# Mixture-of-experts feed-forward layers around a selective state-space scan

A Trainium2 kernel in raw Bass, and a series of changes to it. Each change is traced through the code, then its result is given.

The kernel takes 1024 token rows in two halves of 512 and runs four segments of 17 tiles: eight for the two shared experts, five whole tiles for experts 0 to 4, and four mixed tiles built from 32-row groups. The vector engine computes each token's two expert choices and their destination rows; the gpsimd queue scatters the normalised rows into `xg_dram[s % 2]`, and after the experts have run it gathers their outputs from `yg_dram[s % 2]`. The sync queue moves tiles between these buffers and SBUF, the tensor engine does the matmuls and transposes in PSUM, and the scalar and vector engines evacuate them. A state-space scan of each half is interleaved with the tiles of the following segment. Every engine walks the same list `SCHEDULE`, and hand-placed semaphores order the engines and their DMAs.

## The inputs

The reference program's inputs, by name, type and shape:

~~~text
L0_attn_x: float32 [4, 256, 256]
L0_attn_A_log: float32 [256, 16]
L0_attn_D: float32 [256]
L0_attn_W_xproj: float32 [288, 256]
L0_ffn_w_router: float32 [8, 256]
L0_ffn_wg: float32 [8, 640, 256]
L0_ffn_wu: float32 [8, 640, 256]
L0_ffn_wd: float32 [8, 256, 640]
L0_ffn_sg: float32 [2, 640, 256]
L0_ffn_su: float32 [2, 640, 256]
L0_ffn_sd: float32 [2, 256, 640]
~~~

## The kernel

This version passes the check below. Parts that the changes do not touch are left out, as marked.

~~~python
import concourse.bass as bass
from concourse import mybir
from contextlib import ExitStack
P = 128
B, L, H = 4, 256, 256
N = 16
E, I, NSH = 8, 640, 2
HALF = 512
TT = HALF // P
KC = H // P
IC = I // P
GU = 2 * I
NE = E + NSH
XE = H + 2 * N
WHOLE = 5
GROUP = 32
MIXED = [(5, 5, 5), (0, 0, 2), (1, 1, 3), (6, 6, 7)]
MT = len(MIXED)
STATIC0 = WHOLE * P
FREE0 = STATIC0 + MT * 3 * GROUP
OWN = [g for tile in MIXED for g in tile]
ROOM = [(P if e < WHOLE else 0) + GROUP * OWN.count(e) for e in range(E)]
GROUPS_MAX = 30
OVER_MAX = GROUPS_MAX - MT
ROWS = -(-(FREE0 + GROUPS_MAX * GROUP + P - GROUP) // P) * P
CLEARED = ROWS // P
OVER_ROW = FREE0 + MT * GROUP
OVER_CLEARED = (ROWS - OVER_ROW) // P
STEPS = 16
FILL = 12
BASE = [P * e if e < WHOLE else STATIC0 + GROUP * OWN.index(e) for e in range(E)]
STEP = [STATIC0 + GROUP * OWN.index(e) - P - P * e if e < WHOLE and e in OWN else 0 for e in range(E)]
OVER = [FREE0 - ROOM[e] - BASE[e] - STEP[e] for e in range(E)]
SHARED = [[("shared", E + k, t) for t in range(TT)] for k in range(NSH)]
ROUTED = [("whole", e, e) for e in range(WHOLE)] + [("mixed", None, m) for m in range(MT)]
ORDERS = [SHARED[0] + SHARED[1][:2] + ROUTED + SHARED[1][2:],
          SHARED[0] + SHARED[1][:1] + ROUTED + SHARED[1][1:],
          SHARED[0] + SHARED[1][:2] + ROUTED + SHARED[1][2:],
          SHARED[0] + ROUTED + SHARED[1]]
SEGS = len(ORDERS)
SEG_TILES = len(ORDERS[0])
TILES = SEGS * SEG_TILES
LIST = [tile for order in ORDERS for tile in order]
DIRECT = [set(range(TT + 2)), {0, 1}, {0, 1}, {j for j in range(SEG_TILES) if ORDERS[3][j][0] == "shared"}]
def kind_of(n):
    return LIST[n][0]
def expert_of(n):
    return LIST[n][1]
def index_of(n):
    return LIST[n][2]
def routed(n):
    return kind_of(n) != "shared"
def segment(n):
    return n // SEG_TILES
def first_routed(s):
    return s * SEG_TILES + [t[0] for t in ORDERS[s]].index("whole")
def last_routed(s):
    return s * SEG_TILES + max(j for j, t in enumerate(ORDERS[s]) if t[0] == "mixed")
def loaded(n):
    return n % SEG_TILES not in DIRECT[segment(n)]
def turned(n):
    return sum(1 for m in range(n + 1) if loaded(m))
# ... lines 63 to 65 left out
def mixed_upto(n):
    return sum(1 for m in range(n + 1) if kind_of(m) == "mixed")
def moves(n, q, which):
    return sum(2 if kind_of(m) == "mixed" else 1 for m in range(n + 1) if m % 2 == q and which(m))
# ... lines 70 to 75 left out
def slot_loads(h, m):
    return h * len(range(m % SLOTS, N, SLOTS)) + m // SLOTS + 1
HALVES = KC * N
PER_TILE = 3
SLOTS = 3
S1, S2, S3 = SEG_TILES, 2 * SEG_TILES, 3 * SEG_TILES
SCHEDULE = [
# ... lines 83 to 107 left out
NORM = {key: k for k, key in enumerate(x[1:] for x in SCHEDULE if x[0] == "N1")}
def build(nc, x_in, alog_in, d_in, wx_in, wr_in, wg_in, wu_in, wd_in, sg_in, su_in, sd_in,
# ... lines 110 to 112 left out
    ALU = mybir.AluOpType
    ACT = mybir.ActivationFunctionType
    AX = mybir.AxisListType
    xg_dram = [nc.dram_tensor(f"xg_rows{s}", [TT * P + ROWS, H], fp32, kind="Internal").ap() for s in range(2)]
    yg_dram = [nc.dram_tensor(f"yg_rows{s}", [ROWS, H], fp32, kind="Internal").ap() for s in range(2)]
    bc_dram = nc.dram_tensor("bc_rows", [2, 2 * N, HALF], fp32, kind="Internal").ap()
    ctx = ExitStack()
    with ctx:
        def sb(name, shape, dt=fp32):
            return ctx.enter_context(nc.sbuf_tensor(name, shape, dt))
        def sem(name):
            return ctx.enter_context(nc.semaphore(name))
# ... lines 125 to 189 left out
        ps = ctx.enter_context(nc.psum_tensor("ps", [P, 8 * 512], fp32))
        def gup(p):
            return ps[:, p * 1536:p * 1536 + GU]
        def outp(p):
            return ps[:, p * 1536 + 1280:(p + 1) * 1536]
# ... lines 195 to 198 left out
        def hidden_turned(p):
            return ps[:, p * 1536:p * 1536 + I]
        def rows_turned(p):
            return ps[:, p * 1536 + 768:p * 1536 + 1024]
        s_cst = sem("s_cst")
        s_par = sem("s_par")
        s_xin = sem("s_xin")
        s_xin2 = sem("s_xin2")
        s_w = [[sem(f"s_w{e}_{k}") for k in range(3)] for e in range(NE)]
        s_zero = sem("s_zero")
        s_clr = [sem(f"s_clr{s}") for s in range(3)]
        s_ones = sem("s_ones")
        s_rows = [sem(f"s_rows{s}") for s in range(SEGS)]
        s_alog = sem("s_alog")
        s_aneg = sem("s_aneg")
        s_a = sem("s_a")
        s_rkc = sem("s_rkc")
        s_ach = sem("s_ach")
        s_dch = sem("s_dch")
        s_var = sem("s_var")
# ... lines 219 to 267 left out
        N_CST = 6
        N_SC = 2 * TT * 16
        EARLY = (E + 1, 0)
        LATE = {3: (1, 2), 4: (3, 4), 5: (5,), 6: (6,), 7: (7,)}
        def weights_of(e):
            g, u, d, k = (wg_in, wu_in, wd_in, e) if e < E else (sg_in, su_in, sd_in, e - E)
            return ((w_gu4[:, e, :, 0:I], g[k]), (w_gu4[:, e, :, I:GU], u[k]), (w_dn4[:, e, :, :], d[k]))
        block = ctx.enter_context(nc.Block())
        @block.sync
        def _(sp):
            sp.dma_start(xres[:, 0:TT, :], x_in[0:HALF, :].rearrange("(t p) h -> p t h", p=P)).then_inc(s_xin, 16)
            for dst, src in ((ident[:, :], ident_in), (wr[:, :, :], wr_in), (keys[:, :, :], keys_in),
                             (upper[:, :], upper_in), (slots[:, :], slots_in), (plan[:, :], plan_in)):
                sp.dma_start(dst, src).then_inc(s_cst, 16)
            for k, (dst, src) in enumerate(weights_of(E)):
                sp.dma_start(dst, src).then_inc(s_w[E][k], 16)
            sp.wait_ge(s_zero, 1)
            sp.dma_start(xg_dram[0][TT * P:TT * P + CLEARED * P, :].rearrange("(p a) h -> p a h", p=P),
                         zeros.rearrange("p (a h) -> p a h", a=1).to_broadcast([P, CLEARED, H])
                         ).then_inc(s_clr[0], 16)
            for dst, src in ((aneg[:, :], alog_in), (dpar[:, :], d_in), (wx[:, :, :], wx_in)):
                sp.dma_start(dst, src).then_inc(s_par, 16)
            sp.dma_start(xres[:, TT:, :], x_in[HALF:, :].rearrange("(t p) h -> p t h", p=P)).then_inc(s_xin2, 16)
            def load_weights(e):
                for k, (dst, src) in enumerate(weights_of(e)):
                    sp.dma_start(dst, src).then_inc(s_w[e][k], 16)
            def load_rows(n):
                q, m, rows = n % 2, index_of(n), xg_dram[segment(n) % 2]
                if kind_of(n) == "mixed":
                    a, b = TT * P + FREE0 + m * GROUP, TT * P + STATIC0 + m * 3 * GROUP
                    sp.dma_start(xg[0:GROUP, q, :], rows[a:a + GROUP, :]).then_inc(s_xg[q], 16)
                    sp.dma_start(xg[GROUP:P, q, :], rows[b:b + 3 * GROUP, :]).then_inc(s_xg[q], 16)
                else:
                    a = m * P if kind_of(n) == "shared" else (TT + m) * P
                    sp.dma_start(xg[:, q, :], rows[a:a + P, :]).then_inc(s_xg[q], 16)
            def store_rows(n):
# ... lines 304 to 307 left out
                if kind_of(n) == "mixed":
                    a, b = FREE0 + m * GROUP, STATIC0 + m * 3 * GROUP
                    sp.dma_start(rows[a:a + GROUP, :], ob[0:GROUP, q, :]).then_inc(s_y[q], 16)
                    sp.dma_start(rows[b:b + 3 * GROUP, :], ob[GROUP:P, q, :]).then_inc(s_y[q], 16)
                else:
                    sp.dma_start(rows[m * P:(m + 1) * P, :], ob[:, q, :]).then_inc(s_y[q], 16)
# ... lines 314 to 324 left out
            def body(n):
                near = n + 4 < TILES and segment(n + 4) == segment(n)
                if near:
                    fetch_rows(n + 4)
                if routed(n):
                    store_rows(n)
                if not near:
                    fetch_rows(n + 4)
            def load_bc(h, m):
                sp.dma_start(bcs[m % SLOTS], bc_dram[h].rearrange("(c m) t -> m c t", c=2)[m:m + 1]
                             .to_broadcast([P, 2, HALF])).then_inc(s_bcl[m % SLOTS], 16)
            def states(first, n, part, h):
                for g in half_states(first, n, part):
# ... lines 338 to 341 left out
            for step in SCHEDULE:
# ... lines 343 to 345 left out
                        load_weights(e)
                elif kind == "tiles":
                    for n in range(step[1], step[2]):
                        body(n)
                elif kind == "second":
                    body(step[1])
                elif kind == "scan":
                    first, last, h = step[1:]
                    sp.wait_ge(s_bcd[h], 16)
                    for s in range(2):
                        sp.wait_ge(s_clr[s], 16)
                    sp.wait_ge(s_clr[2], 32)
                    for m in range(SLOTS):
                        if m == SLOTS - 1:
                            sp.wait_ge(s_rows[1 + h], 16)
                            sp.wait_ge(s_sc[1 + h], N_SC)
                        load_bc(h, m)
                    for n in range(first, last):
                        states(first, n, 0, h)
                        body(n)
                        states(first, n, 1, h)
# ... lines 367 to 399 left out
        def _(pe):
            held = []
            def banks_free():
                for semaphore, value in held:
                    pe.wait_ge(semaphore, value)
            def weights_in(e, k):
                pe.wait_ge(s_w[e][k], 16)
# ... lines 407 to 428 left out
            def gate_up(n, free, c0, c1):
                return gate_up_mixed(n, free, c0 * P, c1 * P) if kind_of(n) == "mixed" else gate_up_fixed(n, c0, c1)
# ... lines 431 to 436 left out
            def down_mixed(n, free):
# ... lines 438 to 447 left out
                return ins
            def turn_rows(rows, dst):
                for k in range(KC):
                    last = nc.tensor.transpose(dst[:, k * P:(k + 1) * P], rows[:, k * P:(k + 1) * P], ident[:, :])
                return last
            def turn_hidden(h, dst):
                for c in range(IC):
                    ins = nc.tensor.transpose(dst[:, c * P:(c + 1) * P], h[:, c * P:(c + 1) * P], ident[:, :])
                return ins
            def free_expert(s, group):
                return pe.value_load(table[0:1, bass.ds(s % 2 * GROUPS_MAX + group, 1)], min_val=0, max_val=E - 1)
            def first_use(n, k):
                if n >= SEG_TILES:
                    return
                if kind_of(n) == "mixed":
                    if index_of(n) == 0:
                        for e in range(E):
                            weights_in(e, k)
                elif kind_of(n) == "whole" or index_of(n) == 0:
                    weights_in(expert_of(n), k)
            free = {}
            def rows_of(n):
                if n + 2 < TILES and loaded(n + 2):
                    pe.wait_ge(s_xg[n % 2], 16 * moves(n + 2, n % 2, loaded))
                    turn_rows(xg[:, n % 2, :], rows_turned(n % 2)).then_inc(s_tr, 1)
            def rest_of_gate_up(n):
                if n < TILES:
                    if n > 1:
                        pe.wait_ge(s_ev, n - 1)
                    gate_up(n, free[n], 8, 2 * IC).then_inc(s_up, 1)
            def turn_logits(s):
                pe.wait_ge(s_lgc, s + 1)
                nc.tensor.transpose(bank6[:, P:2 * P], turned_logits, ident[:, :]).then_inc(s_lg, 1)
                held[:] = [(s_neg, s + 1)]
            def first(n, router=None):
                q = n % 2
                if n + 1 < TILES:
                    first_use(n + 1, 0)
                    first_use(n + 1, 1)
                    if loaded(n + 1):
                        pe.wait_ge(s_xtc, turned(n + 1))
                    free[n + 1] = free_expert(segment(n + 1), index_of(n + 1)) if kind_of(n + 1) == "mixed" else None
                    gate_up(n + 1, free[n + 1], 0, 4)
                if router is not None:
                    turn_logits(router)
                if kind_of(n) == "mixed":
                    pe.wait_ge(s_h, n + 1)
                    turn_hidden(hb[:, q, :], hidden_turned(q)).then_inc(s_tr6, 1)
                    rows_of(n)
                if n + 1 < TILES:
                    gate_up(n + 1, free[n + 1], 4, 8).then_inc(s_gate, 1)
                rest_of_gate_up(n + 1)
            def second(n):
                first_use(n, 2)
                if kind_of(n) == "mixed":
                    pe.wait_ge(s_ht, mixed_upto(n))
                    down_mixed(n, free[n]).then_inc(s_dn, 1)
                else:
                    pe.wait_ge(s_h, n + 1)
                    rows_of(n)
                    down_fixed(n).then_inc(s_dn, 1)
            def body(n):
                first(n)
                second(n)
# ... lines 512 to 553 left out
            for step in SCHEDULE:
# ... lines 555 to 610 left out
                elif kind == "Y":
# ... lines 612 to 614 left out
                    for t in range(TT):
# ... lines 616 to 618 left out
                        if t % 2 == 1:
                            last.then_inc(s_yt, 1)
                    held[:] = [(s_yadd, h + 1)]
                elif kind in ("tiles", "scan"):
# ... lines 623 to 633 left out
        def _(act):
            chain = [0]
            def link(ins):
                chain[0] += 1
                ins.then_inc(s_ach, 1)
                act.wait_ge(s_ach, chain[0])
            def tanh(n):
                p = n % 2
                act.wait_ge(s_gate, n + 1)
                nc.scalar.activation(hb[:, p, :], gup(p)[:, 0:I], ACT.Tanh, scale=0.5).then_inc(s_tanh, 1)
            def first(n):
                q = n % 2
                if kind_of(n) == "mixed":
                    act.wait_ge(s_tr6, mixed_upto(n))
                    if n + 2 < TILES:
                        act.wait_ge(s_tr, turned(n + 2))
                    nc.scalar.activation(hb[:, q, :], hidden_turned(q), ACT.Copy).then_inc(s_ht, 1)
                if n + 1 < TILES:
                    if n > 0:
                        act.wait_ge(s_dn, n)
                    tanh(n + 1)
            def second(n):
                q = n % 2
                if n + 2 < TILES and loaded(n + 2):
                    act.wait_ge(s_tr, turned(n + 2))
                    nc.scalar.activation(xt[:, q, :, :].rearrange("p k m -> p (k m)"), rows_turned(q),
                                         ACT.Copy).then_inc(s_xtc, 1)
                if routed(n):
                    act.wait_ge(s_dn, n + 1)
                    before = moves(n - 1, q, routed)
                    if before:
                        act.wait_ge(s_y[q], 16 * before)
                    nc.scalar.activation(ob[:, q, :], outp(q), ACT.Copy).then_inc(s_ev, 1)
            def clear(dst, count, done):
                act.dma_start(dst.rearrange("(p a) h -> p a h", p=P),
                              zeros.rearrange("p (a h) -> p a h", a=1).to_broadcast([P, count, H])).then_inc(done, 16)
            def send_late(n):
                for e in LATE.get(n, ()):
                    for k, (dst, src) in enumerate(weights_of(e)):
                        act.dma_start(dst, src).then_inc(s_w[e][k], 16)
                if n == 9:
                    act.wait_ge(s_zero, 1)
                    clear(xg_dram[1][TT * P:TT * P + CLEARED * P, :], CLEARED, s_clr[1])
                if n == 10:
                    for k in range(2):
                        clear(yg_dram[k][OVER_ROW:, :], OVER_CLEARED, s_clr[2])
            def body(n):
                first(n)
                second(n)
                send_late(n)
            def overflow(s):
                o = s_o[s]
                q = last_ahead_of_overflow(s) % 2
                act.wait_ge(s_pos, s + 1)
                more = act.value_load(limit[0:1, s:s + 1], min_val=0, max_val=OVER_MAX)
                with act.If(more > 0):
                    act.wait_ge(s_clr[2], 32)
                    with act.Fori(0, OVER_MAX) as i:
                        with act.If(more > i):
                            act.wait_ge(o["otr"], i + 1)
                            nc.scalar.activation(xt_o.rearrange("p k m -> p (k m)"), rows_turned(q),
                                                 ACT.Copy).then_inc(o["oxt"], 1)
                            act.wait_ge(o["ogu"], i + 1)
                            nc.scalar.activation(hb_o, gup(q)[:, 0:I], ACT.Tanh, scale=0.5).then_inc(o["otanh"], 1)
                            act.wait_ge(o["ohp"], i + 1)
                            nc.scalar.activation(hb_o, hidden_turned(q), ACT.Copy).then_inc(o["oht"], 1)
# ... lines 700 to 712 left out
            def states(first, n, part, h):
                for g in half_states(first, n, part):
# ... lines 715 to 726 left out
                    nc.scalar.activation(bank[:, :, 1:L], dt[:, d, :].rearrange("p (b t) -> p b t", b=2)[:, :, 1:L],
                                         ACT.Exp, scale=aneg[:, d * N + m:d * N + m + 1]).then_inc(s_ab, 1)
            def exponentials(s):
                act.wait_ge(s_neg, s + 1)
                nc.scalar.activation(ex[:, :, :], ex[:, :, :], ACT.Exp).then_inc(s_ex, 1)
            nc.scalar.preload_act_table_set("exp_and_others")
            for step in SCHEDULE:
                kind = step[0]
                if kind == "T":
                    for b in range(2):
                        act.wait_ge(s_xnp, 2 * NORM[step[1:]] + b + 1)
                        ins = nc.scalar.activation(xnt[:, :, b * 2 * P:(b + 1) * 2 * P],
                                                   state_banks[:, b, :].rearrange("p (d t) -> p d t", d=KC), ACT.Copy)
                        ins.then_inc(s_xnt, 1)
                elif kind == "start":
                    exponentials(0)
                    tanh(0)
                elif kind == "R2" and step[1] == 1:
                    act.wait_ge(s_par, 48)
                    nc.scalar.activation(aneg[:, :], aneg[:, :], ACT.Exp).then_inc(s_alog, 1)
                elif kind == "X1":
                    h = step[1]
                    nc.scalar.preload_act_table_set("natural_log_exp_and_others")
                    for d in range(KC):
                        act.wait_ge(s_dtr, KC * h + d + 1)
                        link(nc.scalar.activation(dt[:, d, :], state_banks[:, d, :], ACT.Abs))
                        link(nc.scalar.activation(dt[:, d, :], dt[:, d, :], ACT.Exp, scale=-1.0))
# ... lines 754 to 759 left out
                    start, last, h = step[1:]
                    for n in range(start, last):
                        states(start, n, 0, h)
                        body(n)
                        states(start, n, 1, h)
                elif kind == "first":
                    first(step[1])
                elif kind == "scored":
                    exponentials(step[2])
                    first(step[1])
                elif kind == "second":
                    second(step[1])
                    send_late(step[1])
                elif kind == "O":
                    overflow(step[1])
        @block.gpsimd
        def _(pool):
            nc.gpsimd.memset(mhalf[:, :], -0.5).then_inc(s_ones, 1)
            pool.wait_ge(s_ones, 2)
            for step in SCHEDULE:
                kind = step[0]
                if kind == "N1":
                    pool.wait_ge(s_var, NORM[step[1:]] + 1)
                    nc.gpsimd.tensor_tensor(rs[:, :], ve[:, :], mhalf[:, :], ALU.pow).then_inc(s_pow, 1)
                elif kind == "N2":
                    if step[1] == "P" and first_shared_load(step[2]) is not None:
                        s = step[2]
                        pool.wait_ge(s_xn, TT * (NORM["P", s] + 1))
                        if s >= 2:
                            pool.wait_ge(s_tr, turned((s - 1) * SEG_TILES - 1))
                        pool.dma_start(xg_dram[s % 2][0:HALF, :].rearrange("(t p) h -> p t h", p=P),
                                       xn["P"]).then_inc(s_rows[s], 16)
                elif kind == "S":
                    s, part = step[1:]
                    if part == 1:
                        pool.wait_ge(s_sc[s], N_SC // 2)
                    elif s < 2:
                        pool.wait_ge(s_clr[s], 16)
                    elif s == 2:
                        for t in range(TT):
                            pool.wait_ge(s_gat[t], 2 * 16 * s)
                    pool.wait_ge(s_dest, s + 1)
                    for t in range(part * (TT // 2), (part + 1) * (TT // 2)):
                        for j in range(2):
                            nc.gpsimd.indirect_dma_start(
                                out=xg_dram[s % 2],
                                out_offset=bass.IndirectOffsetOnAxis(ap=pos[:, s, j, t:t + 1], axis=0),
                                in_=xn["P"][:, t, :], in_offset=None).then_inc(s_sc[s], 16)
                elif kind == "G":
                    s = step[1]
                    for q in range(2):
                        pool.wait_ge(s_y[q], 16 * moves(last_routed(s), q, routed))
                    pool.wait_ge(s_odone, s + 1)
                    if s == 2:
                        pool.wait_ge(s_sc[3], N_SC)
                    pool.wait_ge(s_clr[2], 32)
                    if s > 0:
                        pool.wait_ge(s_comb, TT * s)
                        pool.wait_ge(s_yadd, min(s, 2))
                    for t in range(TT):
                        for j in range(2):
                            nc.gpsimd.indirect_dma_start(
                                out=gat[:, t, j, :], out_offset=None, in_=yg_dram[s % 2],
                                in_offset=bass.IndirectOffsetOnAxis(ap=ypos[:, s, j, t:t + 1], axis=0)
                                ).then_inc(s_gat[t], 16)
                        if t == TT // 2 - 1:
                            for u in range(TT // 2):
                                pool.wait_ge(s_gat[u], 2 * 16 * (s + 1))
                elif kind == "X1":
                    h = step[1]
                    pool.wait_ge(s_bcs, h + 1)
                    pool.dma_start(bc_dram[h].rearrange("n (t l) -> t n l", t=TT),
                                   hh[:, 0, 0:P]).then_inc(s_bcd[h], 16)
                elif kind == "scan":
                    h = step[3]
                    def input_of(g):
                        m, d = g // KC, g % KC
                        pool.wait_ge(s_bcl[m % SLOTS], 16 * slot_loads(h, m))
                        if m > 0:
                            pool.wait_ge(s_scan, HALVES * h + g - KC + 1)
                        nc.gpsimd.tensor_tensor(bx[:, d, :], dtx[:, d, :], bcs[m % SLOTS][:, 0, :],
                                                ALU.mult).then_inc(s_bx, 1)
                    for g in range(KC):
                        pool.wait_ge(s_dtx, KC * h + g + 1)
                        input_of(g)
                    for g in range(HALVES):
                        d = g % KC
                        if g + KC < HALVES:
                            input_of(g + KC)
                        pool.wait_ge(s_hc, HALVES * h + g + 1)
                        if g == 0:
                            pool.wait_ge(s_skip, h + 1)
                        pool.wait_ge(s_acc, HALVES * h + max(g - KC + 1, 0))
                        nc.gpsimd.tensor_tensor(xnt[:, d, :], xnt[:, d, :], hh[:, d, :], ALU.add).then_inc(s_acc, 1)
        @block.vector
        def _(dve):
            chain = [0]
            def link(ins):
                chain[0] += 1
                ins.then_inc(s_dch, 1)
                dve.wait_ge(s_dch, chain[0])
            def over_e(ap):
                return ap.rearrange("p (t a) -> p t a", a=1).to_broadcast([P, TT, E])
            def over_t(ap, count=TT):
                return ap.rearrange("p (a e) -> p a e", a=1).to_broadcast([P, count, E])
            def hidden(n):
                p = n % 2
                h = hb[:, p, :]
                dve.wait_ge(s_tanh, n + 1)
                nc.vector.scalar_tensor_tensor(out=h, in0=h, scalar=1.0, in1=gup(p)[:, 0:I],
                                               op0=ALU.add, op1=ALU.mult).then_inc(s_a, 1)
                dve.wait_ge(s_a, n + 1)
                dve.wait_ge(s_up, n + 1)
                nc.vector.tensor_tensor(h, h, gup(p)[:, I:GU], ALU.mult).then_inc(s_h, 1)
            def first(n):
                if n + 1 < TILES:
                    hidden(n + 1)
            def second(n):
                q = n % 2
                if not routed(n):
                    x = xres[:, segment(n) % 2 * TT + index_of(n), :]
                    dve.wait_ge(s_dn, n + 1)
                    nc.vector.scalar_tensor_tensor(out=x, in0=outp(q), scalar=0.25, in1=x,
                                                   op0=ALU.mult, op1=ALU.add).then_inc(s_ev, 1)
            def body(n):
                first(n)
                second(n)
            def overflow(s):
# ... lines 888 to 890 left out
                with dve.If(more > 0):
                    with dve.Fori(0, OVER_MAX) as i:
                        with dve.If(more > i):
                            dve.wait_ge(o["otanh"], i + 1)
                            nc.vector.scalar_tensor_tensor(out=hb_o, in0=hb_o, scalar=1.0, in1=gup(q)[:, 0:I],
                                                           op0=ALU.add, op1=ALU.mult).then_inc(o["oa"], 1)
                            dve.wait_ge(o["oa"], i + 1)
                            nc.vector.tensor_tensor(hb_o, hb_o, gup(q)[:, I:GU], ALU.mult).then_inc(o["oh"], 1)
                        with dve.Else():
                            dve.sem_inc(s_none, 1)
# ... lines 901 to 903 left out
            def states(those, h):
                for g in those:
# ... lines 906 to 908 left out
                    nc.vector.tensor_tensor_scan(state_banks[:, d, :], state_banks[:, d, :], bx[:, d, :], 0.0,
                                                 ALU.mult, ALU.add).then_inc(s_scan, 1)
                    dve.wait_ge(s_scan, HALVES * h + g + 1)
                    if m > 0:
                        dve.wait_ge(s_acc, HALVES * h + g - KC + 1)
                    nc.vector.tensor_tensor(hh[:, d, :], state_banks[:, d, :], bcs[m % SLOTS][:, 1, :],
                                            ALU.mult).then_inc(s_hc, 1)
            def variance(k, kind, half):
                src = xres[:, half * TT:(half + 1) * TT, :]
                if kind == "P":
                    for t in range(TT):
                        ins = nc.vector.bn_stats(st[:, t, :], src[:, t, :])
                    link(ins)
                for t in range(TT):
                    ins = nc.vector.bn_aggr(mv[:, t, :], st[:, t, :])
                link(ins)
                nc.vector.tensor_scalar(ve[:, :], mv[:, :, 1], 1e-5, None, ALU.add).then_inc(s_var, 1)
            def norm(k, kind, half):
                src = xres[:, half * TT:(half + 1) * TT, :]
                dve.wait_ge(s_pow, k + 1)
                link(nc.vector.tensor_tensor(rt[:, :], rs[:, :], rs[:, :], ALU.mult))
                link(nc.vector.tensor_tensor(rt[:, :], rt[:, :], ve[:, :], ALU.mult))
                link(nc.vector.tensor_scalar(rt[:, :], rt[:, :], -0.5, 1.5, ALU.mult, ALU.add))
                link(nc.vector.tensor_tensor(rt[:, :], rt[:, :], rs[:, :], ALU.mult))
                if kind == "P" and half == 1 and k == NORM["P", 1]:
                    dve.wait_ge(s_rows[0], 16)
                    dve.wait_ge(s_sc[0], N_SC)
                for t in range(TT):
                    nc.vector.tensor_scalar(xn[kind][:, t, :], src[:, t, :], mv[:, t, 0:1], rt[:, t:t + 1],
                                                  ALU.subtract, ALU.mult).then_inc(s_xn, 1)
            def copy_logits(s):
                dve.wait_ge(s_lg, 2 * s + 1)
                nc.vector.tensor_copy(turned_logits, bank6[:, 0:P]).then_inc(s_lgc, 1)
            def route_scores(s):
                dve.wait_ge(s_cst, 16 * N_CST)
                dve.wait_ge(s_lg, 2 * s + 2)
                logits = bank6[:, P:2 * P].rearrange("p (t e) -> p t e", t=TT)
                nc.vector.tensor_scalar(ex[:, :, :], logits[:, :, 0:E], -1.0, 88.0, ALU.mult, ALU.min).then_inc(s_neg, 1)
                dve.wait_ge(s_ex, s + 1)
                link(nc.vector.tensor_scalar(sc[:, :, :], ex[:, :, :], 1.0, None, ALU.add))
                link(nc.vector.reciprocal(sc[:, :, :], sc[:, :, :]))
                for top, one in ((m1, one1), (m2, one2)):
                    link(nc.vector.tensor_reduce(top[:, :], sc[:, :, :], AX.X, ALU.max))
                    link(nc.vector.tensor_tensor(eq[:, :, :], sc[:, :, :], over_e(top[:, :]), ALU.is_equal))
                    link(nc.vector.tensor_tensor(eq[:, :, :], eq[:, :, :], keys[:, :, :], ALU.mult))
                    link(nc.vector.tensor_reduce(kk[:, :], eq[:, :, :], AX.X, ALU.max))
                    link(nc.vector.tensor_tensor(one[:, :, :], keys[:, :, :], over_e(kk[:, :]), ALU.is_equal))
                    if one is one1:
                        link(nc.vector.scalar_tensor_tensor(out=sc[:, :, :], in0=one[:, :, :], scalar=-2.0,
                                                            in1=sc[:, :, :], op0=ALU.mult, op1=ALU.add))
                nc.vector.tensor_tensor(both[:, :, :], one1[:, :, :], one2[:, :, :], ALU.add).then_inc(s_oh, 1)
                link(nc.vector.tensor_tensor(kk[:, :], m1[:, :], m2[:, :], ALU.add))
                link(nc.vector.reciprocal(kk[:, :], kk[:, :]))
                link(nc.vector.tensor_scalar(kk[:, :], kk[:, :], 0.25, None, ALU.mult))
                nc.vector.tensor_tensor(wgt[:, s, 0, :], m1[:, :], kk[:, :], ALU.mult)
                link(nc.vector.tensor_tensor(wgt[:, s, 1, :], m2[:, :], kk[:, :], ALU.mult))
            def route_rows(s):
                dve.wait_ge(s_rk, s + 1)
                nc.vector.tensor_copy(eq[:, :, :].rearrange("p t e -> p (t e)"), bank7[:, 0:TT * E])
                nc.vector.tensor_copy(tot[:, :, :].rearrange("p t e -> p (t e)"),
                                      bank7[:, TT * E:2 * TT * E]).then_inc(s_rkc, 1)
                dve.wait_ge(s_rkc, s + 1)
                for t in range(TT):
                    link(nc.vector.tensor_tensor(pre[:, t + 1, :], pre[:, t, :], tot[:, t, :], ALU.add))
                link(nc.vector.scalar_tensor_tensor(out=nt[:, :], in0=pre[:, TT, :], scalar=1.0 / GROUP,
                                                    in1=room_groups, op0=ALU.mult, op1=ALU.subtract))
                link(nc.vector.tensor_tensor(needs, nt[:, :].rearrange("p (e a) -> p e a", a=1)
                                             .to_broadcast([P, E, STEPS]), slots[:, 0:STEPS].rearrange("p (a c) -> p a c", a=1)
                                             .to_broadcast([P, E, STEPS]), ALU.is_gt))
                link(nc.vector.tensor_reduce(nt[:, :], needs, AX.X, ALU.add))
                link(nc.vector.tensor_tensor_scan(cum[:, :], ones[:, 0:E], nt[:, :], 0.0, ALU.mult, ALU.add))
                link(nc.vector.tensor_tensor(ebase[:, :], cum[:, :], nt[:, :], ALU.subtract))
                link(nc.vector.scalar_tensor_tensor(out=ebase[:, :], in0=ebase[:, :], scalar=float(GROUP), in1=over_on,
                                                    op0=ALU.mult, op1=ALU.add))
                link(nc.vector.tensor_tensor(eq[:, :, :], eq[:, :, :], pre[:, 0:TT, :], ALU.add))
                nc.vector.scalar_tensor_tensor(out=sc[:, :, :], in0=eq[:, :, :], scalar=P - 0.5,
                                               in1=over_t(step_on), op0=ALU.is_gt, op1=ALU.mult)
                link(nc.vector.tensor_tensor(both[:, :, :], eq[:, :, :], over_t(room), ALU.is_ge))
                link(nc.vector.tensor_tensor(both[:, :, :], both[:, :, :], over_t(ebase[:, :]), ALU.mult))
                link(nc.vector.tensor_tensor(eq[:, :, :], eq[:, :, :], sc[:, :, :], ALU.add))
                link(nc.vector.tensor_tensor(eq[:, :, :], eq[:, :, :], both[:, :, :], ALU.add))
                link(nc.vector.tensor_tensor(eq[:, :, :], eq[:, :, :], over_t(base), ALU.add))
                nc.vector.tensor_tensor(one1[:, :, :], one1[:, :, :], eq[:, :, :], ALU.mult)
                link(nc.vector.tensor_tensor(one2[:, :, :], one2[:, :, :], eq[:, :, :], ALU.mult))
                nc.vector.tensor_reduce(m1[:, :], one1[:, :, :], AX.X, ALU.add)
                link(nc.vector.tensor_reduce(m2[:, :], one2[:, :, :], AX.X, ALU.add))
                nc.vector.tensor_scalar(pos[:, s, 0, :], m1[:, :], float(TT * P), None, ALU.add)
                nc.vector.tensor_scalar(pos[:, s, 1, :], m2[:, :], float(TT * P), None, ALU.add).then_inc(s_dest, 1)
                nc.vector.tensor_copy(ypos[:, s, 0, :], m1[:, :])
                nc.vector.tensor_copy(ypos[:, s, 1, :], m2[:, :])
                link(nc.vector.tensor_tensor(
                    over, slots[:, :].rearrange("p (j a) -> p j a", a=1).to_broadcast([P, GROUPS_MAX, E]),
                    over_t(cum[:, :], GROUPS_MAX), ALU.is_ge))
                link(nc.vector.tensor_reduce(tf[:, :], over, AX.X, ALU.add))
                nc.vector.tensor_scalar(limit[0:1, s:s + 1], cum[0:1, E - 1:E], float(-MT), 0.0, ALU.add, ALU.max)
                nc.vector.tensor_scalar(table[0:1, s % 2 * GROUPS_MAX:(s % 2 + 1) * GROUPS_MAX], tf[0:1, :],
                                        float(E - 1), None, ALU.min).then_inc(s_pos, 1)
            def combine(s, t0, t1):
                x = xres[:, s % 2 * TT:(s % 2 + 1) * TT, :]
# ... lines 1008 to 1011 left out
                                                             scalar=wgt[:, s, j, t:t + 1], in1=x[:, t, :],
                                                             op0=ALU.mult, op1=ALU.add)
                        if j == 0 and t > t0 and s < 2:
                            link(nc.vector.bn_stats(st[:, t - 1, :], x[:, t - 1, :]))
                        elif j == 0:
                            link(ins)
                        else:
                            ins.then_inc(s_comb, 1)
                            dve.wait_ge(s_comb, TT * s + t + 1)
                if s < 2:
                    link(nc.vector.bn_stats(st[:, t1 - 1, :], x[:, t1 - 1, :]))
            nc.vector.memset(zeros, 0.0).then_inc(s_zero, 1)
            nc.vector.memset(pre[:, 0, :], 0.0).then_inc(s_boot, 1)
            link(nc.vector.memset(ones[:, :], 1.0))
            nc.vector.memset(rt[:, :], 0.0).then_inc(s_boot, 1)
            dve.wait_ge(s_boot, 2)
            nc.vector.memset(rt[:, :], 0.0).then_inc(s_ones, 1)
            dve.wait_ge(s_xin, 16)
            dve.wait_ge(s_ones, 2)
            done = 0
            for step in SCHEDULE:
                kind = step[0]
                if kind == "N1":
                    if step[1:] == ("P", 1):
                        dve.wait_ge(s_xin2, 16)
                    if step[1] == "A":
                        dve.wait_ge(s_ev, (step[2] + 1) * SEG_TILES)
                    variance(NORM[step[1:]], step[1], step[2] % 2)
                elif kind == "N2":
                    norm(NORM[step[1:]], step[1], step[2] % 2)
                elif kind == "R1":
                    copy_logits(step[1])
                elif kind == "R2":
                    route_rows(step[1])
                    if step[1] == 1:
                        dve.wait_ge(s_alog, 1)
                        nc.vector.tensor_scalar(aneg[:, :], aneg[:, :], -1.0, None, ALU.mult).then_inc(s_aneg, 1)
                        dve.wait_ge(s_aneg, 1)
                elif kind == "start":
                    route_scores(0)
                    hidden(0)
                elif kind == "C":
                    dve.wait_ge(s_ev, done)
                    combine(*step[1:])
                elif kind == "X1":
                    h = step[1]
                    dve.wait_ge(s_bcp, h + 1)
                    nc.vector.tensor_copy(hh[:, 0, 0:P], bank7[:, 0:P]).then_inc(s_bcs, 1)
                    for d in range(KC):
                        dve.wait_ge(s_lnp, KC * h + d + 1)
                        nc.vector.scalar_tensor_tensor(out=dt[:, d, :], in0=state_banks[:, d, :], scalar=0.0,
                                                       in1=dt[:, d, :], op0=ALU.max, op1=ALU.add).then_inc(s_dt, 1)
                        dve.wait_ge(s_dt, KC * h + d + 1)
                        dve.wait_ge(s_xnt, 2 * (NORM["A", h] + 1))
                        nc.vector.tensor_tensor(dtx[:, d, :], dt[:, d, :], xnt[:, d, :], ALU.mult).then_inc(s_dtx, 1)
                elif kind == "Y":
                    h = step[1]
# ... lines 1069 to 1084 left out
                        states(ahead, h)
                        body(n)
                        states(behind, h)
                    done = last
                elif kind == "first":
                    first(step[1])
                elif kind == "scored":
                    route_scores(step[2])
                    first(step[1])
                elif kind == "second":
                    second(step[1])
                    done = step[1] + 1
                elif kind == "O":
                    overflow(step[1])
def kernel(L0_attn_x, L0_attn_A_log, L0_attn_D, L0_attn_W_xproj, L0_ffn_w_router, L0_ffn_wg, L0_ffn_wu,
           L0_ffn_wd, L0_ffn_sg, L0_ffn_su, L0_ffn_sd):
    import numpy as np
    import concourse.bacc as bacc
    from concourse.bass_utils import run_bass_kernel_spmd
# ... lines 1104 to 1125 left out
    args = [nc.dram_tensor("in_" + k, v.shape, mybir.dt.from_np(v.dtype), kind="ExternalInput").ap() for k, v in ins.items()]
    out = nc.dram_tensor("out", (B * L, H), mybir.dt.float32, kind="ExternalOutput").ap()
# ... lines 1128 to 1131 left out
~~~

## The check

Each version is built for the chip and then run in the instruction-level simulator with its race detector on. The run must end, and the outputs must be finite and agree with the reference within bounds. A version can fail by a data race (a PSUM bank conflict among them), a semaphore race, a deadlock, NaN or inf, wrong values, a read of memory that it has not written, or a refusal by the build. The simulator fills memory that was never written with NaN and refuses most reads of bytes that still belong to an earlier tile.

## Change 1, to the kernel above

~~~diff
--- before.py
+++ after.py
@@ -24,8 +24,6 @@
 OVER_MAX = GROUPS_MAX - MT
 ROWS = -(-(FREE0 + GROUPS_MAX * GROUP + P - GROUP) // P) * P
 CLEARED = ROWS // P
-OVER_ROW = FREE0 + MT * GROUP
-OVER_CLEARED = (ROWS - OVER_ROW) // P
 STEPS = 16
 FILL = 12
 BASE = [P * e if e < WHOLE else STATIC0 + GROUP * OWN.index(e) for e in range(E)]
@@ -206,7 +204,7 @@
         s_xin2 = sem("s_xin2")
         s_w = [[sem(f"s_w{e}_{k}") for k in range(3)] for e in range(NE)]
         s_zero = sem("s_zero")
-        s_clr = [sem(f"s_clr{s}") for s in range(3)]
+        s_clr = [sem(f"s_clr{s}") for s in range(2)]
         s_ones = sem("s_ones")
         s_rows = [sem(f"s_rows{s}") for s in range(SEGS)]
         s_alog = sem("s_alog")
@@ -352,9 +350,6 @@
                 elif kind == "scan":
                     first, last, h = step[1:]
                     sp.wait_ge(s_bcd[h], 16)
-                    for s in range(2):
-                        sp.wait_ge(s_clr[s], 16)
-                    sp.wait_ge(s_clr[2], 32)
                     for m in range(SLOTS):
                         if m == SLOTS - 1:
                             sp.wait_ge(s_rows[1 + h], 16)
@@ -674,9 +669,6 @@
                 if n == 9:
                     act.wait_ge(s_zero, 1)
                     clear(xg_dram[1][TT * P:TT * P + CLEARED * P, :], CLEARED, s_clr[1])
-                if n == 10:
-                    for k in range(2):
-                        clear(yg_dram[k][OVER_ROW:, :], OVER_CLEARED, s_clr[2])
             def body(n):
                 first(n)
                 second(n)
@@ -687,7 +679,6 @@
                 act.wait_ge(s_pos, s + 1)
                 more = act.value_load(limit[0:1, s:s + 1], min_val=0, max_val=OVER_MAX)
                 with act.If(more > 0):
-                    act.wait_ge(s_clr[2], 32)
                     with act.Fori(0, OVER_MAX) as i:
                         with act.If(more > i):
                             act.wait_ge(o["otr"], i + 1)
@@ -812,7 +803,6 @@
                     pool.wait_ge(s_odone, s + 1)
                     if s == 2:
                         pool.wait_ge(s_sc[3], N_SC)
-                    pool.wait_ge(s_clr[2], 32)
                     if s > 0:
                         pool.wait_ge(s_comb, TT * s)
                         pool.wait_ge(s_yadd, min(s, 2))
~~~

The change drops the zero fill of the overflow rows of `yg_dram`, with `s_clr[2]` and its waits, and the sync queue's waits on `s_clr` in its scan step. Two things are to be checked: whether every row of `yg_dram` that the gathers read through `ypos` has been stored first, and whether the reads of `xg_dram` in `load_rows` stay ordered after the clears that signal `s_clr[0]` and `s_clr[1]`.

`store_rows` fills rows 0 to 639 from the five whole tiles. The four mixed tiles add 96 rows each from `STATIC0` = 640 and 32 each from `FREE0` = 1024, up to row 1151. The removed fill began at row 1152. `OVER` cancels base, step and room, so an overflowing row lands at `FREE0` + 32 × (groups of earlier experts) + its rank past `ROOM`. Every row in `ypos` therefore lies below group `cum[E - 1]`: groups 0 to 3 are in mixed tiles, the others are those that `limit` counts. The gather still waits for `s_y` and for `s_odone` at s + 1, so it has no use for a zeroed row.

The "S" steps for s = 0 and 1 still wait for `s_clr[s]` at 16. Eight scatters then bring `s_sc[s]` to 128. In the scan of half 0 the sync queue waits for `s_sc[1]` at 128, and segment 1 scatters `xn["P"]` that the vector engine rewrote only after `s_sc[0]` reached 128. That one wait covers both clears. Segment 0's loads come before this scan, since "A" waits for `s_ev` at 17.

Verdict: it passes the check.

Result: the version passed the check.

## Change 2, to the kernel above

This one passes the check and is taken as given; a later change starts from it.

~~~diff
--- before.py
+++ after.py
@@ -475,11 +475,27 @@
                     if n > 1:
                         pe.wait_ge(s_ev, n - 1)
                     gate_up(n, free[n], 8, 2 * IC).then_inc(s_up, 1)
+            def score(s):
+                pe.wait_ge(s_xnt, 2 * (NORM["P", s] + 1))
+                for d in range(KC):
+                    for t in range(TT):
+                        last = nc.tensor.matmul(bank6[t * GROUP:(t + 1) * GROUP, 0:P], wr[:, d, :],
+                                                xnt[:, d, t * P:(t + 1) * P], start=(d == 0), stop=(d == KC - 1))
+                last.then_inc(s_lg, 1)
+                held[:] = []
+            def rank(s):
+                pe.wait_ge(s_oh, s + 1)
+                banks_free()
+                flat = both[:, :, :].rearrange("p t e -> p (t e)")
+                nc.tensor.matmul(bank7[:, 0:TT * E], upper[:, :], flat, start=True, stop=True)
+                nc.tensor.matmul(bank7[:, TT * E:2 * TT * E], ones[:, :], flat, start=True,
+                                 stop=True).then_inc(s_rk, 1)
+                held[:] = [(s_rkc, s + 1)]
             def turn_logits(s):
                 pe.wait_ge(s_lgc, s + 1)
                 nc.tensor.transpose(bank6[:, P:2 * P], turned_logits, ident[:, :]).then_inc(s_lg, 1)
                 held[:] = [(s_neg, s + 1)]
-            def first(n, router=None):
+            def first(n, router=None, ranks=None):
                 q = n % 2
                 if n + 1 < TILES:
                     first_use(n + 1, 0)
~~~

## Change 3, to the kernel above

~~~diff
--- before.py
+++ after.py
@@ -352,9 +352,6 @@
                 elif kind == "scan":
                     first, last, h = step[1:]
                     sp.wait_ge(s_bcd[h], 16)
-                    for s in range(2):
-                        sp.wait_ge(s_clr[s], 16)
-                    sp.wait_ge(s_clr[2], 32)
                     for m in range(SLOTS):
                         if m == SLOTS - 1:
                             sp.wait_ge(s_rows[1 + h], 16)
~~~

The change removes the sync queue's waits on `s_clr[0]`, `s_clr[1]` and `s_clr[2]` at the start of its scan step and leaves the clears in place. Two things are to be checked: whether the row loads from `xg_dram` are ordered after both of its clears by other waits, and whether the overflow stores into `yg_dram` are ordered after the clears that signal `s_clr[2]`.

Each `xg_dram` clear adds 16 to its semaphore, and the gpsimd queue keeps `pool.wait_ge(s_clr[s], 16)` ahead of the first scatter of segments 0 and 1. A segment's eight scatters add 8 × 16 = 128 to `s_sc[s]`, which is `N_SC`. In the scan of half 0, `sp.wait_ge(s_sc[1 + h], N_SC)` stands before the tile loop, so loads issued there follow the clear of `xg_dram[1]`. They follow the other clear too: `norm` for ("P", 1) waits for `s_sc[0]` at 128 before it rewrites the rows that segment 1 scatters. A load issued before the scan step was never behind the removed lines.

Two clears bring `s_clr[2]` to 32. The scalar queue keeps `act.wait_ge(s_clr[2], 32)` in `overflow`, ahead of the loop whose activations form `xt_o` and `hb_o`. An overflow store carries a product of `hb_o`, so it depends on signals sent after that wait. Ordinary stores end at row 1151, below `OVER_ROW` = 1152, and the gather keeps its own wait at 32. Both orders survive without the sync queue's waits.

Verdict: it passes the check.

Result: the version passed the check.

## Change 4, on top of change 1

~~~diff
--- before.py
+++ after.py
@@ -23,7 +23,6 @@
 GROUPS_MAX = 30
 OVER_MAX = GROUPS_MAX - MT
 ROWS = -(-(FREE0 + GROUPS_MAX * GROUP + P - GROUP) // P) * P
-CLEARED = ROWS // P
 STEPS = 16
 FILL = 12
 BASE = [P * e if e < WHOLE else STATIC0 + GROUP * OWN.index(e) for e in range(E)]
@@ -204,7 +203,6 @@
         s_xin2 = sem("s_xin2")
         s_w = [[sem(f"s_w{e}_{k}") for k in range(3)] for e in range(NE)]
         s_zero = sem("s_zero")
-        s_clr = [sem(f"s_clr{s}") for s in range(2)]
         s_ones = sem("s_ones")
         s_rows = [sem(f"s_rows{s}") for s in range(SEGS)]
         s_alog = sem("s_alog")
@@ -279,10 +277,6 @@
                 sp.dma_start(dst, src).then_inc(s_cst, 16)
             for k, (dst, src) in enumerate(weights_of(E)):
                 sp.dma_start(dst, src).then_inc(s_w[E][k], 16)
-            sp.wait_ge(s_zero, 1)
-            sp.dma_start(xg_dram[0][TT * P:TT * P + CLEARED * P, :].rearrange("(p a) h -> p a h", p=P),
-                         zeros.rearrange("p (a h) -> p a h", a=1).to_broadcast([P, CLEARED, H])
-                         ).then_inc(s_clr[0], 16)
             for dst, src in ((aneg[:, :], alog_in), (dpar[:, :], d_in), (wx[:, :, :], wx_in)):
                 sp.dma_start(dst, src).then_inc(s_par, 16)
             sp.dma_start(xres[:, TT:, :], x_in[HALF:, :].rearrange("(t p) h -> p t h", p=P)).then_inc(s_xin2, 16)
@@ -659,16 +653,10 @@
                     if before:
                         act.wait_ge(s_y[q], 16 * before)
                     nc.scalar.activation(ob[:, q, :], outp(q), ACT.Copy).then_inc(s_ev, 1)
-            def clear(dst, count, done):
-                act.dma_start(dst.rearrange("(p a) h -> p a h", p=P),
-                              zeros.rearrange("p (a h) -> p a h", a=1).to_broadcast([P, count, H])).then_inc(done, 16)
             def send_late(n):
                 for e in LATE.get(n, ()):
                     for k, (dst, src) in enumerate(weights_of(e)):
                         act.dma_start(dst, src).then_inc(s_w[e][k], 16)
-                if n == 9:
-                    act.wait_ge(s_zero, 1)
-                    clear(xg_dram[1][TT * P:TT * P + CLEARED * P, :], CLEARED, s_clr[1])
             def body(n):
                 first(n)
                 second(n)
@@ -784,8 +772,6 @@
                     s, part = step[1:]
                     if part == 1:
                         pool.wait_ge(s_sc[s], N_SC // 2)
-                    elif s < 2:
-                        pool.wait_ge(s_clr[s], 16)
                     elif s == 2:
                         for t in range(TT):
                             pool.wait_ge(s_gat[t], 2 * 16 * s)
~~~

The change removes the zero fills of both `xg_dram` buffers, together with `CLEARED`, `clear`, `s_clr` and the gpsimd queue's waits on it. Two things are to be checked: whether the first scatter into each `xg_dram` buffer needs no order that the `s_clr` wait gave, and whether every row of `xg_dram` that `load_rows` reads for a whole or mixed tile has been written by then.

In part 0 of the "S" step for segments 0 and 1, the gpsimd queue now waits only for `s_dest` at s + 1. The lost `s_clr[s]` wait had ordered the scatters behind a fill of the same rows. With the fills gone, no earlier write reaches rows from `TT * P` on in a fresh buffer, so this place needs no further order.

`load_rows` reads whole blocks. Five whole tiles take 128 rows each and four mixed tiles take 32 + 96 each: 1152 distinct rows per segment. The scatters write one row per token and choice, 4 × 2 × 128 = 1024 rows, and those in overflow groups past the fourth lie outside the 1152. At least 128 of the loaded rows have no writer. In segment 0 nothing else has filled `xg_dram[0]` there.

An expert below `WHOLE` with c < 128 rows leaves rows c to 127 of its block unwritten, yet `sp.dma_start(xg[:, q, :], rows[a:a + P, :])` fetches all 128. The simulator holds NaN in them, and the load reads it.

Verdict: it produces NaN or inf.

Result: the version produced NaN or inf.

~~~text
NonfiniteError: xg_rows0 has 2816 nan elements, 8.59375%
~~~

## Change 5, to the kernel above

~~~diff
--- before.py
+++ after.py
@@ -1041,13 +1041,12 @@
                     norm(NORM[step[1:]], step[1], step[2] % 2)
                 elif kind == "R1":
                     copy_logits(step[1])
-                elif kind == "R2":
-                    route_rows(step[1])
-                    if step[1] == 1:
-                        dve.wait_ge(s_alog, 1)
-                        nc.vector.tensor_scalar(aneg[:, :], aneg[:, :], -1.0, None, ALU.mult).then_inc(s_aneg, 1)
-                        dve.wait_ge(s_aneg, 1)
+                elif kind == "decay":
+                    dve.wait_ge(s_alog, 1)
+                    nc.vector.tensor_scalar(aneg[:, :], aneg[:, :], -1.0, None, ALU.mult).then_inc(s_aneg, 1)
+                    dve.wait_ge(s_aneg, 1)
                 elif kind == "start":
+                    copy_logits(0)
                     route_scores(0)
                     hidden(0)
                 elif kind == "C":
@@ -1091,6 +1090,9 @@
                 elif kind == "scored":
                     route_scores(step[2])
                     first(step[1])
+                elif kind == "ranked":
+                    route_rows(step[2])
+                    first(step[1])
                 elif kind == "second":
                     second(step[1])
                     done = step[1] + 1
~~~

The change replaces the vector engine's "R2" branch by a "decay" branch that negates `aneg` and a "ranked" branch that calls `route_rows`, and adds `copy_logits(0)` to "start". Two things are to be checked: whether `copy_logits(0)` runs once, in step with `s_lg` and `s_lgc`, and whether `SCHEDULE` holds the steps by which `route_rows` signals `s_rkc`, `s_dest` and `s_pos` for every segment.

`copy_logits(s)` waits for `s_lg` at 2s + 1, writes `turned_logits` and adds 1 to `s_lgc`. Before the edit only "R1" called it in the printed lines. In "start", `route_scores(0)` needs `s_lg` at 2, and `turn_logits` supplies that second count after waiting for `s_lgc` at 1. So `SCHEDULE`, which the diff does not touch, has ("R1", 0) ahead of "start". The "R1" branch stays, and segment 0 is now copied twice. The second copy waits for `s_lg` at 1, a value that had already admitted the first, and no vector wait on `s_lgc` separates them. Two writes of `turned_logits` are unordered: a data race. The values are equal, yet the pair is still unordered, and `s_lgc` then runs one ahead of `turn_logits(1)`.

In the printed lines `route_rows` was reached only through "R2", and those steps now match no vector branch. `s_dest` stays 0, and the gpsimd queue would stop at `pool.wait_ge(s_dest, s + 1)`. That is a second fault, a deadlock. It ends the run only when nothing can move, while the second copy executes at "start", so the race is met first.

Verdict: it fails with a data race.

Result: the version failed with a data race.

~~~text
RaceCondition: Single-core race (core 0)
WRITE(hh) without proper synchronization with prior op WRITE(hh) which is DVE instruction #23, but this WRITE is only synchronized with DVE instructions through #22.
Prior Instruction I-6626 : DVE TensorCopy wait:S[s_lg]>=1 out=[dt.float32@hh_set+512:[[1024, 128], [1, 128]]] in=[dt.float32@ps_set+3072:[[4096, 128], [1, 128]]]  update:S[s_lgc]++1
Current Instruction I-6628 : DVE TensorCopy wait:S[s_lg]>=1 out=[dt.float32@hh_set+512:[[1024, 128], [1, 128]]] in=[dt.float32@ps_set+3072:[[4096, 128], [1, 128]]]  update:S[s_lgc]++1
~~~

## Change 6, on top of change 2

~~~diff
--- before.py
+++ after.py
@@ -33,15 +33,15 @@
 OVER = [FREE0 - ROOM[e] - BASE[e] - STEP[e] for e in range(E)]
 SHARED = [[("shared", E + k, t) for t in range(TT)] for k in range(NSH)]
 ROUTED = [("whole", e, e) for e in range(WHOLE)] + [("mixed", None, m) for m in range(MT)]
-ORDERS = [SHARED[0] + SHARED[1][:2] + ROUTED + SHARED[1][2:],
+ORDERS = [SHARED[0] + SHARED[1][:1] + ROUTED + SHARED[1][1:],
           SHARED[0] + SHARED[1][:1] + ROUTED + SHARED[1][1:],
           SHARED[0] + SHARED[1][:2] + ROUTED + SHARED[1][2:],
-          SHARED[0] + ROUTED + SHARED[1]]
+          SHARED[0] + SHARED[1][:1] + ROUTED + SHARED[1][1:]]
 SEGS = len(ORDERS)
 SEG_TILES = len(ORDERS[0])
 TILES = SEGS * SEG_TILES
 LIST = [tile for order in ORDERS for tile in order]
-DIRECT = [set(range(TT + 2)), {0, 1}, {0, 1}, {j for j in range(SEG_TILES) if ORDERS[3][j][0] == "shared"}]
+DIRECT = [set(range(TT + 1)), {0, 1}, {0, 1}, {j for j in range(SEG_TILES) if ORDERS[3][j][0] == "shared"}]
 def kind_of(n):
     return LIST[n][0]
 def expert_of(n):
@@ -757,7 +757,7 @@
                 elif kind == "start":
                     exponentials(0)
                     tanh(0)
-                elif kind == "R2" and step[1] == 1:
+                elif kind == "decay":
                     act.wait_ge(s_par, 48)
                     nc.scalar.activation(aneg[:, :], aneg[:, :], ACT.Exp).then_inc(s_alog, 1)
                 elif kind == "X1":
@@ -782,6 +782,8 @@
                     first(step[1])
                 elif kind == "scored":
                     exponentials(step[2])
+                    first(step[1])
+                elif kind == "ranked":
                     first(step[1])
                 elif kind == "second":
                     second(step[1])
@@ -935,6 +937,8 @@
                     for t in range(TT):
                         ins = nc.vector.bn_stats(st[:, t, :], src[:, t, :])
                     link(ins)
+                else:
+                    link(nc.vector.bn_stats(st[:, TT - 1, :], src[:, TT - 1, :]))
                 for t in range(TT):
                     ins = nc.vector.bn_aggr(mv[:, t, :], st[:, t, :])
                 link(ins)
@@ -1034,7 +1038,7 @@
                         else:
                             ins.then_inc(s_comb, 1)
                             dve.wait_ge(s_comb, TT * s + t + 1)
-                if s < 2:
+                if s < 2 and t1 < TT:
                     link(nc.vector.bn_stats(st[:, t1 - 1, :], x[:, t1 - 1, :]))
             nc.vector.memset(zeros, 0.0).then_inc(s_zero, 1)
             nc.vector.memset(pre[:, 0, :], 0.0).then_inc(s_boot, 1)
@@ -1057,13 +1061,12 @@
                     norm(NORM[step[1:]], step[1], step[2] % 2)
                 elif kind == "R1":
                     copy_logits(step[1])
-                elif kind == "R2":
-                    route_rows(step[1])
-                    if step[1] == 1:
-                        dve.wait_ge(s_alog, 1)
-                        nc.vector.tensor_scalar(aneg[:, :], aneg[:, :], -1.0, None, ALU.mult).then_inc(s_aneg, 1)
-                        dve.wait_ge(s_aneg, 1)
+                elif kind == "decay":
+                    dve.wait_ge(s_alog, 1)
+                    nc.vector.tensor_scalar(aneg[:, :], aneg[:, :], -1.0, None, ALU.mult).then_inc(s_aneg, 1)
+                    dve.wait_ge(s_aneg, 1)
                 elif kind == "start":
+                    copy_logits(0)
                     route_scores(0)
                     hidden(0)
                 elif kind == "C":
@@ -1107,6 +1110,9 @@
                 elif kind == "scored":
                     route_scores(step[2])
                     first(step[1])
+                elif kind == "ranked":
+                    route_rows(step[2])
+                    first(step[1])
                 elif kind == "second":
                     second(step[1])
                     done = step[1] + 1
~~~

The change reorders the tiles of two segments, moves the last `bn_stats` of a half from `combine` into `variance`, and handles "decay" and "ranked" steps in place of "R2" on the scalar and vector engines. Two things are to be checked: whether `SCHEDULE` holds the steps that run `route_rows` for every segment and negate `aneg`, and whether `st` is complete for every `t` before `bn_aggr` reads it.

`SCHEDULE` itself is not in the diff. In the version it starts from, `route_rows` and the negation of `aneg` ran, in the printed lines, only under "R2", so its steps carry that name. Neither the vector nor the scalar loop handles "R2" now. `s_dest` stays 0 and the first scatter would wait for it without end: a deadlock to come.

For "A", `combine` writes `st` for t − 1 as each next t begins, and for t1 − 1 when t1 < 4. `variance` adds t = 3 through `link`, whose wait precedes `bn_aggr`. All four entries are complete, so this place holds.

What is met first lies in "start". `route_scores(0)` waits for `s_lg` at 2, which needs `turn_logits` and hence `s_lgc` at 1, so ("R1", 0) already stands ahead of "start" and still calls `copy_logits(0)`. The added call writes `turned_logits` again, behind only `s_lg` at 1, already reached. No vector wait on `s_lgc` lies between the two writes, so they race. The second copy waits only for `s_lg` at 1, so it runs although `s_dest` stays 0, which puts the race ahead of the deadlock.

Verdict: it fails with a data race.

Result: the version failed with a data race.

~~~text
RaceCondition: Single-core race (core 0)
WRITE(hh) without proper synchronization with prior op WRITE(hh) which is DVE instruction #23, but this WRITE is only synchronized with DVE instructions through #22.
Prior Instruction I-6632 : DVE TensorCopy wait:S[s_lg]>=1 out=[dt.float32@hh_set+512:[[1024, 128], [1, 128]]] in=[dt.float32@ps_set+3072:[[4096, 128], [1, 128]]]  update:S[s_lgc]++1
Current Instruction I-6634 : DVE TensorCopy wait:S[s_lg]>=1 out=[dt.float32@hh_set+512:[[1024, 128], [1, 128]]] in=[dt.float32@ps_set+3072:[[4096, 128], [1, 128]]]  update:S[s_lgc]++1
~~~
